# A change to a kernel

A Trainium2 kernel in Tile. Each change is traced through the code before it is run; then its result is given, and at the end why.

## The inputs

From the reference program:

~~~python
kernel_name = 'mk_conv_preact_d2_conv_nchw256_329d81'
~~~

The reference program's inputs, by name, type and shape:

~~~text
x: float32 [4, 256, 48, 48]
L0_conv_conv_w: float32 [256, 256, 3, 3]
L0_conv_conv_b: float32 [256]
L0_conv_bn_gamma: float32 [256]
L0_conv_bn_beta: float32 [256]
L0_conv_bn_mean: float32 [256]
L0_conv_bn_var: float32 [256]
L0_conv_qkv_w: float32 [768, 256]
L0_conv_qkv_b: float32 [768]
L0_conv_proj_w: float32 [256, 256]
L0_conv_proj_b: float32 [256]
L1_conv_W_cat: float32 [45, 256, 3, 3]
L1_conv_W_scale: float32 [256, 1536, 1, 1]
L1_conv_gamma: float32 [256]
L1_conv_beta: float32 [256]
~~~

## The kernel

This version passes the check below. Parts that the changes do not touch are left out, as marked.

~~~python
from contextlib import ExitStack
import concourse.bass as bass
import concourse.tile as tile
from concourse import mybir
from concourse.masks import make_identity
from concourse._compat import with_exitstack
F32 = mybir.dt.float32
F32R = mybir.dt.float32r
AF = mybir.ActivationFunctionType
ALU = mybir.AluOpType
AX = mybir.AxisListType
PSUM = bass.MemoryType.PSUM
B, C, HH, WW = 4, 256, 48, 48
N = HH * WW
P = 128
NH = C // P
HEADS = 8
D = C // HEADS
QS = float(D) ** -0.5
R = 8
CH = R * WW
NCK = N // CH
NT = N // P
TPC = CH // P
GSIZE = C // 32
DILATIONS = (1, 6, 12, 24, 36)
NG = 9 * len(DILATIONS)
EPS = 1e-5
PADW = WW + 2
QC = 512
SAFE = 60.0
DIRECT = (8,)
CATS = 4
PRODS = 5
CONV_B, BN_G, BN_B, BN_M, BN_V, Q_B, K_B, PROJ_B, G1, B1 = range(10)
NVEC = 10
# ... lines 37 to 49 left out
):
    nc = tc.nc
    const = ctx.enter_context(tc.tile_pool(name="const", bufs=1))
    small = ctx.enter_context(tc.tile_pool(name="small", bufs=2))
    vec = const.tile([P, NVEC, NH], F32, tag="vec", name="vec")
    nc.gpsimd.dma_start(out=vec, in_=vecs)
    ident = const.tile([P, P], F32, tag="ident", name="ident")
    make_identity(nc, ident)
    gsum = const.tile([P, P // GSIZE], F32, tag="gsum", name="gsum")
# ... lines 59 to 61 left out
    gmat = const.tile([P, P], F32, tag="gmat", name="gmat")
# ... lines 63 to 68 left out
    )
    def rstd_of(dst, var):
        nc.vector.tensor_scalar(dst, var, EPS, None, ALU.add)
        nc.scalar.activation(dst, dst, AF.Sqrt)
        nc.vector.reciprocal(dst, dst)
    def group_stats(t, psum_tile, pool, tag):
        st = pool.tile([P, NH, NCK, 6], F32, tag="gn_st", name=f"gn_st_{tag}")
        mv = pool.tile([P, NH, 2], F32, tag="gn_mv", name=f"gn_mv_{tag}")
        for h in range(NH):
            for c in range(NCK):
                nc.vector.bn_stats(st[:, h, c, :], t[:, h, c * CH : (c + 1) * CH])
            nc.vector.bn_aggr(mv[:, h, :], st[:, h].rearrange("p c s -> p (c s)"))
        return group_norm_of(mv, psum_tile, pool, tag)
    def group_norm_of(mv, psum_tile, pool, tag):
        mean = pool.tile([P, NH], F32, tag="gn_mean", name=f"gn_mean_{tag}")
        rstd = pool.tile([P, NH], F32, tag="gn_rstd", name=f"gn_rstd_{tag}")
# ... lines 85 to 87 left out
        d2 = pool.tile([P, NH], F32, tag="gn_d2", name=f"gn_d2_{tag}")
# ... lines 89 to 95 left out
    def normalized(pool, tag, name, t, mean, rstd):
        gn = pool.tile([P, NH, PADW * PADW], F32, tag=tag, name=name)
# ... lines 98 to 112 left out
    def window(gn, h, r0, dy, dx):
        return gn[:, h, 1 + r0 + dy : 1 + r0 + dy + R, 1 + dx : 1 + dx + WW]
    def conv_norm(pool, tag):
        bn_s = pool.tile([P, NH], F32, tag="bn_s", name=f"bn_s_{tag}")
        bn_t = pool.tile([P, NH], F32, tag="bn_t", name=f"bn_t_{tag}")
        rstd_of(bn_s, vec[:, BN_V, :])
        nc.vector.tensor_tensor(bn_s, bn_s, vec[:, BN_G, :], ALU.mult)
        nc.vector.tensor_tensor(bn_t, vec[:, CONV_B, :], vec[:, BN_M, :], ALU.subtract)
        nc.vector.tensor_tensor(bn_t, bn_t, bn_s, ALU.mult)
        nc.vector.tensor_tensor(bn_t, bn_t, vec[:, BN_B, :], ALU.add)
        return bn_s, bn_t
    def batch_norm_of(yst, pool, tag):
        ymv = pool.tile([P, NH, 2], F32, tag="ymv", name=f"ymv_{tag}")
        ysc = pool.tile([P, NH], F32, tag="ysc", name=f"ysc_{tag}")
        ysh = pool.tile([P, NH], F32, tag="ysh", name=f"ysh_{tag}")
        for o in range(NH):
            nc.vector.bn_aggr(ymv[:, o, :], yst[:, o].rearrange("p c s -> p (c s)"))
        rstd_of(ysc, ymv[:, :, 1])
        nc.vector.tensor_tensor(ysc, ysc, vec[:, G1, :], ALU.mult)
        nc.vector.tensor_tensor(ysh, ymv[:, :, 0], ysc, ALU.mult)
        nc.vector.tensor_tensor(ysh, vec[:, B1, :], ysh, ALU.subtract)
        return ysc, ysh
    def general():
# ... lines 136 to 138 left out
        with tc.tile_pool(name="g_x", bufs=1) as g_x, tc.tile_pool(
            name="g_s", bufs=2
        ) as g_s, tc.For_i(0, B, 1) as b:
            xt = g_x.tile([P, NH, N], F32, tag="gx", name="gx")
# ... lines 143 to 153 left out
            with tc.tile_pool(name="g_y", bufs=1) as g_y:
                yt = g_y.tile([P, NH, N], F32, tag="gy", name="gy")
                st = g_y.tile([P, NH, NCK, 6], F32, tag="gst", name="gst")
# ... lines 157 to 163 left out
        with tc.tile_pool(name="g_f", bufs=1) as g_f:
            st = g_f.tile([P, B, NH, NCK, 6], F32, tag="gst", name="gst_all")
            for b in range(B):
                nc.sync.dma_start(out=st[:, b], in_=st_d[b])
            sta = g_f.tile([P, NH, B * NCK, 6], F32, tag="gsta", name="gsta")
# ... lines 169 to 171 left out
            for b in range(B):
                yt = g_f.tile([P, NH, N], F32, tag="gy", name=f"gyf_{b}")
                xt = g_f.tile([P, NH, N], F32, tag="gx", name=f"gxf_{b}")
# ... lines 175 to 186 left out
    def general_layer0(xt, g_s):
        with tc.tile_pool(name="g_w0", bufs=1) as w0, tc.tile_pool(
            name="g_act0", bufs=1
        ) as act0, tc.tile_pool(name="g_work0", bufs=2) as work0, tc.tile_pool(
            name="g_ps_s", bufs=3, space=PSUM
        ) as ps_s, tc.tile_pool(name="g_ps_a", bufs=1, space=PSUM) as ps_a:
            wc = w0.tile([P, NH, 9, C], F32, tag="wc", name="g_wc")
            wqkv = w0.tile([P, NH, 3, C], F32, tag="wqkv", name="g_wqkv")
            wp = w0.tile([P, NH, C], F32, tag="wp", name="g_wp")
            vb = w0.tile([P, C], F32, tag="vb", name="g_vb")
# ... lines 197 to 200 left out
            ones = w0.tile([P, D], F32, tag="ones", name="g_ones")
            nc.vector.memset(ones, 1.0)
            neg = w0.tile([P, P], F32, tag="neg", name="g_neg")
            nc.vector.memset(neg, -1.0)
            bn_s, bn_t = conv_norm(w0, "g")
            def ps2(name):
                return ps_s.tile([P, 2, 512], F32, tag="s", name=name)
            mean, rstd = group_stats(xt, lambda: ps2("g_ps_st")[:, 0, :], g_s, "g0")
            gn = normalized(act0, "a", "g_gn", xt, mean, rstd)
            hid = act0.tile([P, NH, N], F32, tag="h", name="g_hid")
# ... lines 211 to 226 left out
            q = act0.tile([P, NH, PADW * PADW], F32, tag="a", name="g_q")
            k_ = act0.tile([P, NH, N], F32, tag="k", name="g_k")
            vT = act0.tile([P, NT, C], F32, tag="v", name="g_vT")
# ... lines 230 to 259 left out
            ao = act0.tile([P, NH, N], F32, tag="h", name="g_ao")
            for g in range(NH):
                for c in range(NCK):
                    cols = slice(c * CH, (c + 1) * CH)
                    mxp = work0.tile([P, TPC, 4, NCK], F32, tag="mxp", name=f"g_mxp_{g}_{c}")
                    mx = work0.tile([P, TPC, 4], F32, tag="mx", name=f"g_mx_{g}_{c}")
# ... lines 266 to 284 left out
                    mxb = work0.tile([P, TPC, P], F32, tag="mxb", name=f"g_mxb_{g}_{c}")
# ... lines 286 to 294 left out
                    mrow = work0.tile([P, CH], F32, tag="mrow", name=f"g_mrow_{g}_{c}")
                    nc.vector.tensor_copy(mrow, pt[:, 0, :CH])
                    num = ps_a.tile([P, 512], F32, tag="num", name=f"g_num_{g}_{c}")
                    den = ps_a.tile([P, 512], F32, tag="den", name=f"g_den_{g}_{c}")
                    for m in range(NT):
                        ps = []
                        for pair in range(2):
# ... lines 302 to 319 left out
                            p = work0.tile(
# ... lines 321 to 335 left out
                    rden = work0.tile([P, CH], F32, tag="rden", name=f"g_rden_{g}_{c}")
# ... lines 337 to 355 left out
    def general_layer1(xt, yt, st, g_s):
        with tc.tile_pool(name="g_w1", bufs=1) as w1, tc.tile_pool(
            name="g_work1", bufs=2
        ) as work1, tc.tile_pool(name="g_ps_1", bufs=1, space=PSUM) as ps_1:
            wcat = w1.tile([P, NH, 9, NG], F32, tag="wcat", name="g_wcat")
            wsc = w1.tile([P, (1 + len(DILATIONS)) * NH, C], F32, tag="wsc", name="g_wsc")
            nc.sync.dma_start(out=wcat, in_=cat_w)
            nc.sync.dma_start(out=wsc, in_=scale_w)
            def misc(name):
                return ps_1.tile([P, 512], F32, tag="misc", name=name, bufs=2)
# ... lines 366 to 368 left out
            for c in range(NCK):
# ... lines 370 to 380 left out
                lg = work1.tile([NG, CH], F32, tag="lw", name=f"g_lg_{c}")
# ... lines 382 to 388 left out
                mx = work1.tile([P, nb], F32, tag="mx1", name=f"g_mx1_{c}")
                nc.vector.tensor_reduce(mx, lt, AX.X, ALU.max)
                e = work1.tile([P, nb, 9], F32, tag="e1", name=f"g_e1_{c}")
# ... lines 392 to 395 left out
                sm = work1.tile([P, nb], F32, tag="sm1", name=f"g_sm1_{c}")
# ... lines 397 to 407 left out
                w = work1.tile([NG, CH], F32, tag="lw", name=f"g_w_{c}")
                nc.scalar.copy(w, pw[:NG, :CH])
                wv = w.rearrange("p (r w) -> p r w", w=WW)
                py = ps_1.tile([P, 2, 512], F32, tag="y", name=f"g_py_{c}")
                def mix(n, rhs):
                    for o in range(NH):
                        for i in range(NH):
                            nc.tensor.matmul(
                                py[:, o, :CH],
                                wsc[:, n * NH + i, o * P : (o + 1) * P],
                                rhs(i),
                                start=(n == 0 and i == 0),
                                stop=(n == len(DILATIONS) and i == NH - 1),
                            )
                mix(0, lambda i: window(gn, i, c * R, 0, 0))
                for n, d in enumerate(DILATIONS):
                    cat = work1.tile([P, NH, CH], F32, tag="cat", name=f"g_cat_{c}_{n}")
# ... lines 425 to 428 left out
                    for sy, sx in taps:
# ... lines 430 to 437 left out
                        pb = ps_1.tile([P, 512], F32, tag="w", name=f"g_wb_{c}_{k}", bufs=2)
# ... lines 439 to 455 left out
                        prod = work1.tile([P, NH, CH], F32, tag="prod", name=f"g_prod_{c}_{k}")
# ... lines 457 to 464 left out
    hsum = const.tile([P, P // D], F32, tag="hsum", name="hsum")
    nc.vector.tensor_reduce(hsum, ident.rearrange("p (g k) -> p g k", k=D), AX.X, ALU.add)
    hmat = const.tile([P, P], F32, tag="hmat", name="hmat")
# ... lines 468 to 471 left out
    bound = const.tile([P, B, NH], F32, tag="bound", name="bound")
    x1_d = tc.dram_tile([B, P, NH, N], F32, name="x1_d")
    y_d = tc.dram_tile([B, P, NH, N], F32, name="y_d")
    with tc.tile_pool(name="w", bufs=1) as wpool, tc.tile_pool(
        name="act", bufs=1
    ) as act, tc.manual_schedule():
        def image_of(src, b):
            return src[b].rearrange("(h p) r w -> p h (r w)", p=P)
        def keep(tag, name):
            return act.tile([P, NH, N], F32, tag=tag, name=name)
# ... lines 482 to 484 left out
        wc = wpool.tile([P, NH, 9, C], F32, tag="wc", name="wc")
        wqkv = wpool.tile([P, NH, 3, C], F32, tag="wqkv", name="wqkv")
        wp = wpool.tile([P, NH, C], F32, tag="wp", name="wp")
        vbc = wpool.tile([P, NH], F32, tag="vbc", name="vbc")
        wcat = wpool.tile([P, NH, 9, NG], F32, tag="wcat", name="wcat")
        wsc = wpool.tile([P, (1 + len(DILATIONS)) * NH, C], F32, tag="wsc", name="wsc")
# ... lines 491 to 494 left out
        nc.gpsimd.dma_start(out=vbc, in_=v_b.rearrange("(h p) -> p h", p=P))
        nc.gpsimd.dma_start(out=wcat, in_=cat_w)
        nc.gpsimd.dma_start(out=wsc, in_=scale_w)
        ones = wpool.tile([P, D], F32, tag="ones", name="ones")
        nc.gpsimd.memset(ones, 1.0)
        pick = wpool.tile([2 * NG, NG], F32R, tag="pick", name="pick")
        nc.vector.tensor_tensor(
            pick, ident[: 2 * NG, :NG], ident[: 2 * NG, NG : 2 * NG], ALU.add
        )
        lgs = [wpool.tile([P, CH], F32, tag=f"lg{j}", name=f"lg{j}") for j in range(2)]
        for lg in lgs:
            nc.gpsimd.memset(lg, 0.0)
        yst = wpool.tile([P, NH, B * NCK, 6], F32, tag="yst", name="yst")
        bn_s, bn_t = conv_norm(wpool, "f")
        pads = []
        for j in range(2):
            t = act.tile([P, NH, PADW * PADW], F32, tag=f"pad{j}", name=f"pad{j}")
# ... lines 512 to 518 left out
        def inside(t, h, r0=0, rows=HH):
            return t[:, h, 1 + r0 : 1 + r0 + rows, 1 : 1 + WW]
        def rows_of(t):
            return t.rearrange("p (r w) -> p r w", w=WW)
        def normalize(dst, src, mean, rstd, h):
            nc.vector.tensor_scalar(
                dst, src, mean[:, h : h + 1], rstd[:, h : h + 1], ALU.subtract, ALU.mult
            )
        class Norm:
            def __init__(self, tag, b):
                self.name = f"{tag}_{b}"
                self.st = small.tile([P, NH, NCK, 6], F32, tag=f"st{tag}", name=f"st{self.name}")
                self.mv = small.tile([P, NH, 2], F32, tag=f"mv{tag}", name=f"mv{self.name}")
            def part(self, h, c, t):
                nc.vector.bn_stats(self.st[:, h, c, :], t)
            def finish(self, psum_tile):
                mean = small.tile([P, NH], F32, tag="gmean", name=f"gmean_{self.name}")
                rstd = small.tile([P, NH], F32, tag="grstd", name=f"grstd_{self.name}")
                d2 = small.tile([P, NH], F32, tag="gd2", name=f"gd2_{self.name}")
# ... lines 538 to 548 left out
                pv = psum_tile(f"pv_{self.name}")
                nc.tensor.matmul(pv[:, :NH], gmat, d2, start=True, stop=True)
                rstd_of(rstd, pv[:, :NH])
                self.mean, self.rstd = mean, rstd
        MM = 27.0 / 16 * CH
        def conv_qkv(b, gn, psum_tile, q, k_, vT, after):
            hid = keep("h", f"hid_{b}")
            for c in range(NCK):
                for o in range(NH):
# ... lines 558 to 569 left out
                    nc.scalar.activation(
                        hid[:, o, c * CH : (c + 1) * CH], pc[:, :CH], AF.Relu,
                        bias=bn_t[:, o : o + 1], scale=bn_s[:, o : o + 1],
                    )
                    yield MM
            for c in range(NCK):
                cols = slice(c * CH, (c + 1) * CH)
                for g in range(NH):
                    for s, dst, bias in ((0, q, Q_B), (1, k_, K_B)):
# ... lines 579 to 587 left out
                        nc.scalar.activation(
                            dst[:, g, cols], pq[:, :CH], AF.Identity, bias=vec[:, bias, g : g + 1]
                        )
                        yield 2 * MM
            qm = small.tile([P, NH], F32, tag="qm", name=f"qm_{b}")
            km = small.tile([P, NH], F32, tag="km", name=f"km_{b}")
            for t in range(0, NT, 2):
                pv = psum_tile(f"pv_{b}_{t}").rearrange("p (s c) -> p s c", s=2)
                for s in range(2):
                    for i in range(NH):
# ... lines 598 to 603 left out
                        )
                nc.scalar.copy(vT[:, t : t + 2, :], pv)
                if t // 2 < 4:
                    dst, src, g = ((qm, q, 0), (qm, q, 1), (km, k_, 0), (km, k_, 1))[t // 2]
                    nc.vector.tensor_reduce(
                        dst[:, g : g + 1], src[:, g, :], AX.X, ALU.max, apply_absolute_value=True
                    )
                if t // 2 == 4:
                    nc.vector.tensor_tensor(qm, qm, km, ALU.mult)
                    nc.vector.tensor_scalar(qm, qm, QS, None, ALU.mult)
                yield 4 * MM * C / CH
            pb = psum_tile(f"pb_{b}")
            nc.tensor.matmul(pb[:, :NH], hmat, qm, start=True, stop=True)
            nc.vector.tensor_copy(bound[:, b, :], pb[:, :NH])
            after()
        CONV_QKV = MM * (NCK * NH * (18 + 4) + NT * 2 * C / CH)
        def attention(b, q, k_, vT, pools, spare, project):
            ps_s, ps_a, work0 = pools
            ao = keep("h", f"ao_{b}")
            units = [(g, q0) for q0 in range(0, N, QC) for g in range(NH)]
            heads = [slice(j * D, (j + 1) * D) for j in range(4)]
            def ps2(name):
                return ps_s.tile([P, 2, 512], F32, tag="s", name=name)
            def scores(u, m):
                g, q0 = units[u]
                n = min(QC, N - q0)
                ss = [ps2(f"se_{b}_{u}_{m}_{pair}") for pair in range(2)]
                for j, r in enumerate(heads):
                    nc.tensor.matmul(
                        ss[j // 2][:, j % 2, :n],
                        k_[r, g, m * P : (m + 1) * P],
                        q[r, g, q0 : q0 + n],
                        start=True,
                        stop=True,
                    )
                ps = []
                for pair in range(2):
                    p = work0.tile(
                        [P, 2, QC], F32, tag=f"p{pair}", name=f"p_{b}_{u}_{m}_{pair}", bufs=3
                    )
                    nc.scalar.activation(p[:, :, :n], ss[pair][:, :, :n], AF.Exp, scale=QS)
                    ps.append(p)
                return ps
            state = {}
            def weigh(u, m, ps):
                g, q0 = units[u]
                n = min(QC, N - q0)
                if m == 0:
                    state[u] = dict(
                        num=ps_a.tile([P, 512], F32, tag="num", name=f"num_{b}_{u}"),
                        acc=work0.tile([P, 4, QC], F32, tag="acc", name=f"acc_{b}_{u}"),
                    )
                st = state[u]
                for j, r in enumerate(heads):
                    nc.tensor.matmul(
                        st["num"][r, :n],
                        vT[:, m, g * P + j * D : g * P + (j + 1) * D],
                        ps[j // 2][:, j % 2, :n],
                        start=(m == 0),
                        stop=(m == NT - 1),
                    )
                if m in DIRECT:
                    if m == DIRECT[0]:
                        st["den"] = ps_a.tile([P, 512], F32, tag="den", name=f"den_{b}_{u}")
                    sums(u, [p[:, jj, :n] for p in ps for jj in range(2)], m == DIRECT[0], False)
                elif m == 0:
                    st["first"] = ps
                else:
                    for pair in range(2):
                        a = st["acc"][:, 2 * pair : 2 * pair + 2, :n]
                        other = st["first"][pair][:, :, :n] if m == 1 else a
                        nc.vector.tensor_tensor(a, other, ps[pair][:, :, :n], ALU.add)
                if m == NT - 1:
                    st["out"] = work0.tile([P, QC], F32, tag="out", name=f"no_{b}_{u}")
                    nc.vector.tensor_copy(st["out"][:, :n], st["num"][:, :n])
            def sums(u, rhs, start, stop):
                for j, r in enumerate(heads):
                    nc.tensor.matmul(state[u]["den"][r, : rhs[j].shape[1]], ones, rhs[j],
                                     start=start, stop=stop)
            def close(u):
                g, q0 = units[u]
                n = min(QC, N - q0)
                st = state[u]
                sums(u, [st["acc"][:, j, :n] for j in range(4)], False, True)
                t = work0.tile([P, QC], F32, tag="rden", name=f"rt_{b}_{u}", bufs=1)
                nc.vector.transpose(t[:, :n], st["den"][:, :n])
                rc = work0.tile([P, QC // D], F32, tag="rc", name=f"rc_{b}_{u}")
                nc.vector.reciprocal(
                    rc[:, : n // D], t[:, :n].rearrange("p (k d) -> p k d", d=D)[:, :, 0]
                )
                nc.vector.transpose(
                    t[:, :n].rearrange("p (k d) -> p k d", d=D),
                    rc[:, : n // D].unsqueeze(2).to_broadcast([P, n // D, D]),
                )
                nc.vector.tensor_tensor(
                    ao[:, g, q0 : q0 + n], st["out"][:, :n], t[:, :n], ALU.mult
                )
                state.pop(u)
            steps = [(u, m) for u in range(len(units)) for m in range(NT)]
            prev = None
            chunk = 0
            for i, (u, m) in enumerate(steps):
                ps = scores(u, m)
                if prev is not None:
                    weigh(*steps[i - 1], prev)
                prev = ps
                if m == 2 and u:
                    close(u - 1)
                if m == 6 and u % NH == 0:
                    while (chunk + 1) * CH <= units[u][1]:
                        project(chunk, ao, ps2(f"pp_{b}_{chunk}"))
                        chunk += 1
                if m > 4 and u > 1 and spare:
                    spare.pop(0)(ps_a)
            while spare:
                spare.pop(0)(ps_a)
            weigh(*steps[-1], prev)
            close(len(units) - 1)
            return ao, chunk
        def project(b, c, ao, pp, norm):
            t = pads[b % 2]
            for o in range(NH):
                for g in range(NH):
                    nc.tensor.matmul(
                        pp[:, o, :CH],
                        wp[:, g, o * P : (o + 1) * P],
                        ao[:, g, c * CH : (c + 1) * CH],
                        start=(g == 0),
                        stop=(g == NH - 1),
                    )
                x1 = inside(t, o, c * R, R)
                nc.vector.scalar_tensor_tensor(
                    out=x1, in0=rows_of(pp[:, o, :CH]), scalar=pbias[:, o : o + 1], in1=x1,
                    op0=ALU.add, op1=ALU.add,
                )
                norm.part(o, c, x1)
                nc.sync.dma_start(
                    out=rows_of(x1_d[b, :, o, c * CH : (c + 1) * CH]), in_=x1
                )
        def taps_of(c, n):
            d = DILATIONS[n]
            moves = [(0, 0)] + [
                (sy, sx) for sy in (-1, 0, 1) for sx in (-1, 0, 1) if sy or sx
            ]
            for sy, sx in moves:
                oy, ox = sy * d, sx * d
                y0, y1 = max(c * R, -oy), min(c * R + R, HH - oy)
                x0, x1 = max(0, -ox), min(WW, WW - ox)
                if y0 < y1 and x0 < x1:
                    yield 9 * n + 3 * (sy + 1) + sx + 1, oy, ox, y0, y1, x0, x1
        def spread(taps, own):
            rest = [(n, i) for n in taps if n not in own for i in range(len(taps[n]))]
            mine = [(n, i) for n in taps if n in own for i in range(len(taps[n]))]
            both = [((i + 0.5) / len(t), t[i]) for t in (rest, mine) for i in range(len(t))]
            return [t for _, t in sorted(both)]
        TAP_ELEMENTS = sum(
# ... lines 760 to 764 left out
        def dynamic_filters(b, ao, chunk, norm, other, pools):
# ... lines 766 to 768 left out
            def misc(name):
                return ps_m.tile([P, 512], F32, tag="misc", name=name)
            def run(ns):
                while ns > 0:
                    got = next(other, None)
                    if got is None:
                        return
                    spent[0] += got
                    ns -= got
            def weights(c):
                pg = misc(f"pg_{b}_{c}")
                for i in range(NH):
                    for k in range(9):
                        for s in range(2):
                            nc.tensor.matmul(
                                pg[64 * s : 64 * s + NG, :CH],
                                wcat[:, i, k, :],
                                window(gn, i, (c + s) * R, k // 3 - 1, k % 3 - 1),
                                start=(i == 0 and k == 0),
                                stop=(i == NH - 1 and k == 8),
                            )
                        yield MM
                lg = lgs[(c // 2) % 2]
                for s in range(2):
                    nc.scalar.copy(lg[64 * s : 64 * s + NG, :], pg[64 * s : 64 * s + NG, :CH])
                yield 0
                pt = misc(f"pt1_{b}_{c}")
# ... lines 796 to 801 left out
                e = work1.tile([P, 2 * TPC, NG], F32, tag="e1", name=f"e1_{b}_{c}", bufs=1)
# ... lines 803 to 805 left out
                mx = small.tile([P, nb], F32, tag="mx1", name=f"mx1_{b}_{c}")
# ... lines 807 to 814 left out
                sm = small.tile([P, nb], F32, tag="sm1", name=f"sm1_{b}_{c}")
# ... lines 816 to 821 left out
                parts = work1.tile(
                    [P, 2 * TPC, 2, NG], F32, tag="parts", name=f"parts_{b}_{c}", bufs=1
                )
                head = work1.tile([P, 2 * TPC, NG], F32R, tag="head", name=f"head_{b}_{c}", bufs=1)
                yield 0
                nc.vector.tensor_copy(head, e)
                nc.vector.tensor_copy(parts[:, :, 0, :], head.bitcast(F32))
                yield 0
                nc.vector.tensor_tensor(parts[:, :, 1, :], e, parts[:, :, 0, :], ALU.subtract)
                yield 0
                out = []
                for s in range(2):
# ... lines 834 to 840 left out
                    w = work1.tile([2 * NG, CH], F32R, tag="w", name=f"w_{b}_{c + s}", bufs=4)
                    nc.scalar.copy(w, pw[: 2 * NG, :CH])
                    out.append(w)
                    yield 0
                ready[c], ready[c + 1] = out
            ready = {}
            GUIDE = 2 * NCK // 2 * 9 * MM
            run(6000)
            while chunk < NCK:
                project(b, chunk, ao, ps_y.tile([P, 2, 512], F32, tag="y", name=f"pp_{b}_{chunk}"), norm)
                chunk += 1
            run(3000)
            for _ in norm.finish(misc):
                run(1500)
            for h in range(NH):
                normalize(inside(gn, h), inside(gn, h), norm.mean, norm.rstd, h)
                run(2000)
            for got in weights(0):
                if not got:
                    run(1000)
            mixes = NCK * (1 + len(DILATIONS)) * NH * NH * MM
            left = (CONV_QKV - spent[0]) if other is not None else 0.0
            rate = (max(left, 0.0) + GUIDE * (NCK // 2 - 1) * 2 / NCK + mixes) / TAP_ELEMENTS
            queue = []
            tap = 0
# ... lines 866 to 884 left out
            def mix(c, n, o, rhs, last=False):
                def go():
                    if n == 0 and o == 0:
                        py[c] = ps_y.tile([P, 2, 512], F32, tag="y", name=f"py_{b}_{c}")
# ... lines 889 to 896 left out
                    if last and o == NH - 1:
                        done(c)
                    return NH * MM
                return go
            def done(c):
                cols = slice(c * CH, (c + 1) * CH)
                yc = work1.tile([P, NH, CH], F32, tag="y", name=f"y_{b}_{c}")
                nc.scalar.copy(yc, py.pop(c)[:, :, :CH])
                for o in range(NH):
                    nc.vector.bn_stats(yst[:, o, b * NCK + c, :], yc[:, o, :])
                nc.sync.dma_start(out=y_d[b, :, :, cols], in_=yc)
            py = {}
            pace = [0.0, 0]
            STEPS = 36.0
            for c in range(NCK):
                if b == B - 1 and c == 1:
                    for bb, (ty, tx) in enumerate(again):
                        nc.sync.dma_start(out=ty[:, :, :N], in_=y_d[bb])
                        nc.sync.dma_start(out=tx[:, :, :N], in_=x1_d[bb])
# ... lines 916 to 927 left out
                for n, at in order:
                    k, oy, ox, y0, y1, x0, x1 = taps[n][at]
                    if at == 0:
                        cat = work1.tile(
# ... lines 932 to 934 left out
                        if n in own:
                            acc = ps_c.tile(
# ... lines 937 to 943 left out
                    pw = ps_w.tile([P, 512], F32, tag="w", name=f"wb_{b}_{c}_{k}")
# ... lines 945 to 960 left out
                    else:
                        prod = work1.tile(
# ... lines 963 to 993 left out
        pbias = wpool.tile([P, NH], F32, tag="pbias", name="pbias")
        norm0 = Norm("n0", 0)
        for h in range(NH):
            for c in range(NCK):
                norm0.part(h, c, x_first[:, h, c * CH : (c + 1) * CH])
        xs_next = []
        def stats_of(b, pool):
            norm = Norm("n0", b)
            for c in range(NCK):
                t = pool.tile([P, NH, CH], F32, tag="y", name=f"xst_{b}_{c}")
                nc.sync.dma_start(out=t, in_=image_of(x, b)[:, :, c * CH : (c + 1) * CH])
                for h in range(NH):
                    norm.part(h, c, t[:, h, :])
            return norm
        def merged(gen, at, work):
            total = 0.0
            for got in gen:
                total += got
                if work is not None and total > at:
                    work()
                    work = None
                yield got
        for b in range(B + 1):
            with tc.tile_pool(name=f"work1_{b}", bufs=2) as work1, tc.tile_pool(
                name=f"ps_c_{b}", bufs=2, space=PSUM
            ) as ps_c, tc.tile_pool(name=f"ps_w_{b}", bufs=3, space=PSUM) as ps_w, tc.tile_pool(
                name=f"ps_y_{b}", bufs=1, space=PSUM
            ) as ps_y, tc.tile_pool(name=f"ps_m_{b}", bufs=1, space=PSUM) as ps_m:
                def psc(name):
                    return ps_c.tile([P, 512], F32, tag="c", name=name)
                other = iter(())
                if b < B:
                    if b == 0:
                        for _ in norm0.finish(psc):
                            pass
                        for h in range(NH):
                            normalize(inside(pads[0], h), rows_of(x_first[:, h, :]), norm0.mean,
                                      norm0.rstd, h)
                    q, k_ = keep("q", f"q_{b}"), keep("k", f"k_{b}")
                    vT = act.tile([P, NT, C], F32, tag="v", name=f"vT_{b}")
                    norms = {}
                    def prepare(b=b, work1=work1):
                        if b + 1 < B:
                            norms[b + 1] = stats_of(b + 1, work1)
                    other = merged(
                        conv_qkv(b, pads[b % 2], psc, q, k_, vT, lambda: None), 40000.0, prepare
                    )
                if b == 0:
                    for _ in other:
                        pass
                    pb0 = psc("pb0")
# ... lines 1045 to 1051 left out
                else:
                    if b == B:
                        again = [
                            (keep("q", "y_0"), keep("k", "x1_0")),
                            (act.tile([P, NH, N], F32, tag="v", name="y_1"), pad_0),
                            (wpool.tile([P, NH, N], F32, tag="wc", name="y_2"), keep("h", "x1_2")),
# ... lines 1058 to 1061 left out
            def load_pad(b):
                for h in range(NH):
                    nc.sync.dma_start(
                        out=inside(pads[b % 2], h), in_=x[b, h * P : (h + 1) * P]
                    )
            load_pad(b)
            spare = []
            if b + 1 < B:
                load_pad(b + 1)
                nn = norms[b + 1]
                fin = [None]
                def step(ps_a, nn=nn, fin=fin, b=b):
                    if fin[0] is None:
                        fin[0] = nn.finish(
                            lambda name: ps_a.tile([P, 512], F32, tag="den", name=name)
                        )
                    next(fin[0], None)
                def piece(h, r0, b=b, nn=nn):
                    t = inside(pads[(b + 1) % 2], h, r0, R)
                    return lambda ps_a: normalize(t, t, nn.mean, nn.rstd, h)
                spare = [("den", step)] * 3 + [
                    ("any", piece(h, r0)) for h in range(NH) for r0 in range(0, HH, R)
                ]
            norm1 = Norm("n1", b)
            with tc.tile_pool(name=f"work0_{b}", bufs=2) as work0, tc.tile_pool(
                name=f"ps_s_{b}", bufs=3, space=PSUM
            ) as ps_s, tc.tile_pool(name=f"ps_a_{b}", bufs=1, space=PSUM) as ps_a:
# ... lines 1089 to 1093 left out
        with tc.tile_pool(name="last", bufs=1) as last:
            t = [last.tile([P, NH, N], F32, tag=f"last{j}", name=f"last{j}") for j in range(2)]
# ... lines 1096 to 1109 left out
    def unsafe():
        with tc.tile_pool(name="flag", bufs=1) as fp, tc.tile_pool(
            name="ps_f", bufs=1, space=PSUM
        ) as ps_f:
            okay = fp.tile([P, B * NH], F32, tag="okay", name="okay")
# ... lines 1115 to 1117 left out
            ones = fp.tile([P, 1], F32, tag="ones", name="flag_ones")
            nc.vector.memset(ones, 1.0)
            pf = ps_f.tile([P, 512], F32, tag="f", name="pf")
            nc.tensor.matmul(pf[:1, : B * NH], ones, okay, start=True, stop=True)
            count = fp.tile([1, 1], F32, tag="count", name="count")
            nc.vector.tensor_reduce(count, pf[:1, : B * NH], AX.X, ALU.add)
            flag = fp.tile([1, 1], mybir.dt.int32, tag="flag", name="flag")
# ... lines 1125 to 1144 left out
):
# ... lines 1146 to 1148 left out
    def halves(w):
        w = np.asarray(w)
        w = w.reshape(w.shape[0] // P, P, *w.shape[1:])
        return np.ascontiguousarray(np.swapaxes(w, 0, 1))
    def conv_weight(w):
        w = np.asarray(w)
        return halves(w.reshape(w.shape[0], w.shape[1], 9).transpose(1, 2, 0))
# ... lines 1156 to 1180 left out
    args = [
        nc.dram_tensor(f"in_{n}", a.shape, mybir.dt.from_np(a.dtype), kind="ExternalInput").ap()
        for n, a in arrays.items()
    ]
    args.append(nc.dram_tensor("out", (B, C, HH, WW), F32, kind="ExternalOutput").ap())
# ... lines 1186 to 1190 left out
~~~

## The check

Each version is built for the chip and then run in the instruction-level simulator with its race detector on. The run must end, and the outputs must be finite and agree with the reference within bounds. A version can fail by a data race, a semaphore race, a deadlock, NaN or inf, wrong values, a read of memory that it has not written, or a refusal by the build. The simulator fills memory that was never written with NaN and refuses most reads of bytes that still belong to an earlier tile. Tile gives a tile its slot at its first write; tiles of one tag take their slots in the order in which the code first writes them, while other ready work may be reordered; a deadlock over slots is found when the kernel is built. The race detector takes semaphore waits and drains, with what follows from them, as order. Queue order serves between TensorE's matmuls and transposes, except in the row-tile case below; on another engine it does not order a compute instruction's write after an earlier compute instruction's read, whatever the distance. It also counts as data races, when nothing orders them, two engines on one PSUM bank and 32-partition quadrant, reads included; two matmuls from different row tiles of one tiling mode into one bank and quadrant; and two Pool instructions in which different Q7 cores both read or both write the same 16 partitions, the cores being counted from each operand's start partition. A wait on an engine's compute instruction covers its earlier compute instructions. Most reads of SBUF or PSUM bytes last written under another tensor's name are refused, padding included.

## Change 1, to the kernel above

~~~diff
--- before.py
+++ after.py
@@ -29,7 +29,7 @@
 PADW = WW + 2
 QC = 512
 SAFE = 60.0
-DIRECT = (8,)
+DIRECT = (5, 11)
 CATS = 4
 PRODS = 5
 CONV_B, BN_G, BN_B, BN_M, BN_V, Q_B, K_B, PROJ_B, G1, B1 = range(10)
@@ -550,6 +550,10 @@
                 nc.tensor.matmul(pv[:, :NH], gmat, d2, start=True, stop=True)
                 rstd_of(rstd, pv[:, :NH])
                 self.mean, self.rstd = mean, rstd
+                self.shift = small.tile([P, NH], F32, tag="gshift", name=f"gshift_{self.name}")
+                nc.vector.scalar_tensor_tensor(
+                    out=self.shift, in0=mean, scalar=-1.0, in1=rstd, op0=ALU.mult, op1=ALU.mult
+                )
         MM = 27.0 / 16 * CH
         def conv_qkv(b, gn, psum_tile, q, k_, vT, after):
             hid = keep("h", f"hid_{b}")
@@ -572,6 +576,8 @@
                         bias=bn_t[:, o : o + 1], scale=bn_s[:, o : o + 1],
                     )
                     yield MM
+            part = small.tile([P, 2, NH, NCK], F32, tag="qkpart", name=f"qkpart_{b}")
+            top = small.tile([P, 2, NH], F32, tag="qktop", name=f"qktop_{b}")
             for c in range(NCK):
                 cols = slice(c * CH, (c + 1) * CH)
                 for g in range(NH):
@@ -588,9 +594,11 @@
                         nc.scalar.activation(
                             dst[:, g, cols], pq[:, :CH], AF.Identity, bias=vec[:, bias, g : g + 1]
                         )
+                        nc.vector.tensor_reduce(
+                            part[:, s, g, c : c + 1], dst[:, g, cols], AX.X, ALU.max,
+                            apply_absolute_value=True,
+                        )
                         yield 2 * MM
-            qm = small.tile([P, NH], F32, tag="qm", name=f"qm_{b}")
-            km = small.tile([P, NH], F32, tag="km", name=f"km_{b}")
             for t in range(0, NT, 2):
                 pv = psum_tile(f"pv_{b}_{t}").rearrange("p (s c) -> p s c", s=2)
                 for s in range(2):
@@ -603,102 +611,93 @@
                             stop=(i == NH - 1),
                         )
                 nc.scalar.copy(vT[:, t : t + 2, :], pv)
-                if t // 2 < 4:
-                    dst, src, g = ((qm, q, 0), (qm, q, 1), (km, k_, 0), (km, k_, 1))[t // 2]
-                    nc.vector.tensor_reduce(
-                        dst[:, g : g + 1], src[:, g, :], AX.X, ALU.max, apply_absolute_value=True
-                    )
-                if t // 2 == 4:
-                    nc.vector.tensor_tensor(qm, qm, km, ALU.mult)
-                    nc.vector.tensor_scalar(qm, qm, QS, None, ALU.mult)
+                if t == 0:
+                    nc.vector.tensor_reduce(top, part, AX.X, ALU.max)
+                    nc.vector.tensor_tensor(top[:, 0], top[:, 0], top[:, 1], ALU.mult)
+                    nc.vector.tensor_scalar(top[:, 0], top[:, 0], QS, None, ALU.mult)
                 yield 4 * MM * C / CH
             pb = psum_tile(f"pb_{b}")
-            nc.tensor.matmul(pb[:, :NH], hmat, qm, start=True, stop=True)
+            nc.tensor.matmul(pb[:, :NH], hmat, top[:, 0], start=True, stop=True)
             nc.vector.tensor_copy(bound[:, b, :], pb[:, :NH])
             after()
         CONV_QKV = MM * (NCK * NH * (18 + 4) + NT * 2 * C / CH)
         def attention(b, q, k_, vT, pools, spare, project):
             ps_s, ps_a, work0 = pools
             ao = keep("h", f"ao_{b}")
-            units = [(g, q0) for q0 in range(0, N, QC) for g in range(NH)]
+            whole, rest = N // QC * QC, N % QC
+            units = [[(g, q0, QC, 0)] for q0 in range(0, whole, QC) for g in range(NH)]
+            units.append([(g, whole, rest, g * rest) for g in range(NH)])
+            assert NH * rest == QC
             heads = [slice(j * D, (j + 1) * D) for j in range(4)]
             def ps2(name):
                 return ps_s.tile([P, 2, 512], F32, tag="s", name=name)
             def scores(u, m):
-                g, q0 = units[u]
-                n = min(QC, N - q0)
                 ss = [ps2(f"se_{b}_{u}_{m}_{pair}") for pair in range(2)]
-                for j, r in enumerate(heads):
-                    nc.tensor.matmul(
-                        ss[j // 2][:, j % 2, :n],
-                        k_[r, g, m * P : (m + 1) * P],
-                        q[r, g, q0 : q0 + n],
-                        start=True,
-                        stop=True,
-                    )
-                ps = []
+                for g, q0, n, at in units[u]:
+                    for j, r in enumerate(heads):
+                        nc.tensor.matmul(
+                            ss[j // 2][:, j % 2, at : at + n],
+                            k_[r, g, m * P : (m + 1) * P],
+                            q[r, g, q0 : q0 + n],
+                            start=True,
+                            stop=True,
+                        )
+                p = work0.tile([P, 4, QC], F32, tag="p", name=f"p_{b}_{u}_{m}", bufs=3)
                 for pair in range(2):
-                    p = work0.tile(
-                        [P, 2, QC], F32, tag=f"p{pair}", name=f"p_{b}_{u}_{m}_{pair}", bufs=3
-                    )
-                    nc.scalar.activation(p[:, :, :n], ss[pair][:, :, :n], AF.Exp, scale=QS)
-                    ps.append(p)
-                return ps
+                    nc.scalar.activation(
+                        p[:, 2 * pair : 2 * pair + 2, :], ss[pair], AF.Exp, scale=QS
+                    )
+                return p
             state = {}
-            def weigh(u, m, ps):
-                g, q0 = units[u]
-                n = min(QC, N - q0)
+            def weigh(u, m, p):
                 if m == 0:
                     state[u] = dict(
                         num=ps_a.tile([P, 512], F32, tag="num", name=f"num_{b}_{u}"),
                         acc=work0.tile([P, 4, QC], F32, tag="acc", name=f"acc_{b}_{u}"),
                     )
                 st = state[u]
-                for j, r in enumerate(heads):
-                    nc.tensor.matmul(
-                        st["num"][r, :n],
-                        vT[:, m, g * P + j * D : g * P + (j + 1) * D],
-                        ps[j // 2][:, j % 2, :n],
-                        start=(m == 0),
-                        stop=(m == NT - 1),
-                    )
+                for i, (g, q0, n, at) in enumerate(units[u]):
+                    for j, r in enumerate(heads):
+                        nc.tensor.matmul(
+                            st["num"][r, at : at + n],
+                            vT[:, m, g * P + j * D : g * P + (j + 1) * D],
+                            p[:, j, at : at + n],
+                            start=(m == 0 and i == 0),
+                            stop=(m == NT - 1),
+                        )
                 if m in DIRECT:
                     if m == DIRECT[0]:
                         st["den"] = ps_a.tile([P, 512], F32, tag="den", name=f"den_{b}_{u}")
-                    sums(u, [p[:, jj, :n] for p in ps for jj in range(2)], m == DIRECT[0], False)
+                    sums(u, p, m == DIRECT[0], False)
                 elif m == 0:
-                    st["first"] = ps
+                    st["first"] = p
                 else:
-                    for pair in range(2):
-                        a = st["acc"][:, 2 * pair : 2 * pair + 2, :n]
-                        other = st["first"][pair][:, :, :n] if m == 1 else a
-                        nc.vector.tensor_tensor(a, other, ps[pair][:, :, :n], ALU.add)
+                    other = st["first"] if m == 1 else st["acc"]
+                    nc.vector.tensor_tensor(st["acc"], other, p, ALU.add)
                 if m == NT - 1:
                     st["out"] = work0.tile([P, QC], F32, tag="out", name=f"no_{b}_{u}")
-                    nc.vector.tensor_copy(st["out"][:, :n], st["num"][:, :n])
+                    nc.scalar.copy(st["out"], st["num"])
             def sums(u, rhs, start, stop):
                 for j, r in enumerate(heads):
-                    nc.tensor.matmul(state[u]["den"][r, : rhs[j].shape[1]], ones, rhs[j],
-                                     start=start, stop=stop)
+                    nc.tensor.matmul(
+                        state[u]["den"][r, :], ones, rhs[:, j, :], start=start, stop=stop
+                    )
             def close(u):
-                g, q0 = units[u]
-                n = min(QC, N - q0)
-                st = state[u]
-                sums(u, [st["acc"][:, j, :n] for j in range(4)], False, True)
+                sums(u, state[u]["acc"], False, True)
+                st = state.pop(u)
                 t = work0.tile([P, QC], F32, tag="rden", name=f"rt_{b}_{u}", bufs=1)
-                nc.vector.transpose(t[:, :n], st["den"][:, :n])
+                nc.vector.transpose(t, st["den"])
                 rc = work0.tile([P, QC // D], F32, tag="rc", name=f"rc_{b}_{u}")
-                nc.vector.reciprocal(
-                    rc[:, : n // D], t[:, :n].rearrange("p (k d) -> p k d", d=D)[:, :, 0]
+                nc.vector.reciprocal(rc, t.rearrange("p (k d) -> p k d", d=D)[:, :, 0])
+                nc.vector.transpose(
+                    t.rearrange("p (k d) -> p k d", d=D),
+                    rc.unsqueeze(2).to_broadcast([P, QC // D, D]),
                 )
-                nc.vector.transpose(
-                    t[:, :n].rearrange("p (k d) -> p k d", d=D),
-                    rc[:, : n // D].unsqueeze(2).to_broadcast([P, n // D, D]),
-                )
-                nc.vector.tensor_tensor(
-                    ao[:, g, q0 : q0 + n], st["out"][:, :n], t[:, :n], ALU.mult
-                )
-                state.pop(u)
+                for g, q0, n, at in units[u]:
+                    nc.vector.tensor_tensor(
+                        ao[:, g, q0 : q0 + n], st["out"][:, at : at + n], t[:, at : at + n],
+                        ALU.mult,
+                    )
             steps = [(u, m) for u in range(len(units)) for m in range(NT)]
             prev = None
             chunk = 0
@@ -710,7 +709,7 @@
                 if m == 2 and u:
                     close(u - 1)
                 if m == 6 and u % NH == 0:
-                    while (chunk + 1) * CH <= units[u][1]:
+                    while (chunk + 1) * CH <= units[u][0][1]:
                         project(chunk, ao, ps2(f"pp_{b}_{chunk}"))
                         chunk += 1
                 if m > 4 and u > 1 and spare:
@@ -731,6 +730,7 @@
                         start=(g == 0),
                         stop=(g == NH - 1),
                     )
+            for o in range(NH):
                 x1 = inside(t, o, c * R, R)
                 nc.vector.scalar_tensor_tensor(
                     out=x1, in0=rows_of(pp[:, o, :CH]), scalar=pbias[:, o : o + 1], in1=x1,
@@ -787,10 +787,12 @@
                                 start=(i == 0 and k == 0),
                                 stop=(i == NH - 1 and k == 8),
                             )
-                        yield MM
+                        if k % 3 == 2:
+                            yield 3 * MM
                 lg = lgs[(c // 2) % 2]
                 for s in range(2):
                     nc.scalar.copy(lg[64 * s : 64 * s + NG, :], pg[64 * s : 64 * s + NG, :CH])
+                yield 0
                 yield 0
                 pt = misc(f"pt1_{b}_{c}")
                 for t in range(TPC):
@@ -828,7 +830,8 @@
                 nc.vector.tensor_copy(parts[:, :, 0, :], head.bitcast(F32))
                 yield 0
                 nc.vector.tensor_tensor(parts[:, :, 1, :], e, parts[:, :, 0, :], ALU.subtract)
-                yield 0
+                for _ in range(3):
+                    yield 0
                 out = []
                 for s in range(2):
                     pw = misc(f"pw_{b}_{c + s}")
@@ -845,7 +848,7 @@
                 ready[c], ready[c + 1] = out
             ready = {}
             GUIDE = 2 * NCK // 2 * 9 * MM
-            run(6000)
+            run(3500)
             while chunk < NCK:
                 project(b, chunk, ao, ps_y.tile([P, 2, 512], F32, tag="y", name=f"pp_{b}_{chunk}"), norm)
                 chunk += 1
@@ -857,9 +860,9 @@
                 run(2000)
             for got in weights(0):
                 if not got:
-                    run(1000)
+                    run(1300)
             mixes = NCK * (1 + len(DILATIONS)) * NH * NH * MM
-            left = (CONV_QKV - spent[0]) if other is not None else 0.0
+            left = (CONV_QKV - spent[0] - 9000.0) if other is not None else 0.0
             rate = (max(left, 0.0) + GUIDE * (NCK // 2 - 1) * 2 / NCK + mixes) / TAP_ELEMENTS
             queue = []
             tap = 0
@@ -900,14 +903,14 @@
                 return go
             def done(c):
                 cols = slice(c * CH, (c + 1) * CH)
-                yc = work1.tile([P, NH, CH], F32, tag="y", name=f"y_{b}_{c}")
+                yc = work1.tile([P, NH, CH], F32, tag="y", name=f"y_{b}_{c}", bufs=3)
                 nc.scalar.copy(yc, py.pop(c)[:, :, :CH])
                 for o in range(NH):
                     nc.vector.bn_stats(yst[:, o, b * NCK + c, :], yc[:, o, :])
                 nc.sync.dma_start(out=y_d[b, :, :, cols], in_=yc)
             py = {}
             pace = [0.0, 0]
-            STEPS = 36.0
+            STEPS = 24.0
             for c in range(NCK):
                 if b == B - 1 and c == 1:
                     for bb, (ty, tx) in enumerate(again):
@@ -996,23 +999,30 @@
         for h in range(NH):
             for c in range(NCK):
                 norm0.part(h, c, x_first[:, h, c * CH : (c + 1) * CH])
-        xs_next = []
-        def stats_of(b, pool):
-            norm = Norm("n0", b)
+        def stats_of(b, pool, norm):
+            def load(c):
+                t = pool.tile([P, NH, CH], F32, tag="y", name=f"xst_{b}_{c}", bufs=3)
+                nc.sync.dma_start(out=t, in_=image_of(x, b)[:, :, c * CH : (c + 1) * CH])
+                return t
+            ahead = load(0)
+            yield
             for c in range(NCK):
-                t = pool.tile([P, NH, CH], F32, tag="y", name=f"xst_{b}_{c}")
-                nc.sync.dma_start(out=t, in_=image_of(x, b)[:, :, c * CH : (c + 1) * CH])
+                t = ahead
+                if c + 1 < NCK:
+                    ahead = load(c + 1)
                 for h in range(NH):
                     norm.part(h, c, t[:, h, :])
-            return norm
-        def merged(gen, at, work):
+                    yield
+        def merged(gen, at, every, work):
             total = 0.0
             for got in gen:
                 total += got
-                if work is not None and total > at:
-                    work()
-                    work = None
+                if total > at:
+                    next(work, None)
+                    at += every
                 yield got
+            for _ in work:
+                pass
         for b in range(B + 1):
             with tc.tile_pool(name=f"work1_{b}", bufs=2) as work1, tc.tile_pool(
                 name=f"ps_c_{b}", bufs=2, space=PSUM
@@ -1031,12 +1041,13 @@
                                       norm0.rstd, h)
                     q, k_ = keep("q", f"q_{b}"), keep("k", f"k_{b}")
                     vT = act.tile([P, NT, C], F32, tag="v", name=f"vT_{b}")
-                    norms = {}
-                    def prepare(b=b, work1=work1):
-                        if b + 1 < B:
-                            norms[b + 1] = stats_of(b + 1, work1)
+                    nn, stats = None, iter(())
+                    if b + 1 < B:
+                        nn = Norm("n0", b + 1)
+                        stats = stats_of(b + 1, work1, nn)
                     other = merged(
-                        conv_qkv(b, pads[b % 2], psc, q, k_, vT, lambda: None), 40000.0, prepare
+                        conv_qkv(b, pads[b % 2], psc, q, k_, vT, lambda: None), 40000.0, 6000.0,
+                        stats,
                     )
                 if b == 0:
                     for _ in other:
@@ -1068,7 +1079,6 @@
             spare = []
             if b + 1 < B:
                 load_pad(b + 1)
-                nn = norms[b + 1]
                 fin = [None]
                 def step(ps_a, nn=nn, fin=fin, b=b):
                     if fin[0] is None:
@@ -1078,7 +1088,9 @@
                     next(fin[0], None)
                 def piece(h, r0, b=b, nn=nn):
                     t = inside(pads[(b + 1) % 2], h, r0, R)
-                    return lambda ps_a: normalize(t, t, nn.mean, nn.rstd, h)
+                    return lambda ps_a: nc.scalar.activation(
+                        t, t, AF.Identity, bias=nn.shift[:, h : h + 1], scale=nn.rstd[:, h : h + 1]
+                    )
                 spare = [("den", step)] * 3 + [
                     ("any", piece(h, r0)) for h in range(NH) for r0 in range(0, HH, R)
                 ]
~~~

### Trace

1. The hunks, in order.
- `DIRECT` goes from `(8,)` to `(5, 11)`: this moves the steps that write the `den` bank.
- `finish` gains `self.shift` (`small`, tag `gshift`, [P, 2]).
- `conv_qkv`: `part` and `top` replace `qm` and `km`, and `hmat` multiplies `top[:, 0]`.
- `attention`: there are 9 units instead of 10, the last packing both g at 256 columns each. `p` is one [P, 4, QC] tile with bufs=3, and `num` is copied out on ScalarE.
- `close` and `sums` use whole tiles, and the `project` test uses `units[u][0][1]`.
- `project`: the matmuls of both o come before the VectorE work.
- `weights`, `run`, `left` and `STEPS`: pacing. Tag `y` gets bufs=3.
- `stats_of` and `merged`: the loads of the next image become a generator.
- `piece`: a ScalarE activation with `shift` and `rstd`.

2. Shapes of the units. N = 2304, so `whole` = 2048 and `rest` = 256, and `NH * rest == QC` holds (512). Units 0..7 carry q0 = 0, 0, 512, 512, ..., 1536, 1536. Unit 8 carries (0, 2048, 256, 0) and (1, 2048, 256, 256). Every column of `ao` is written once.

3. Do the packed matmuls lose data in `num`? `start=(m == 0 and i == 0)`: for i = 0 each head j clears the bits of its own quadrant over the bank and writes columns 0:256. For i = 1 the start is off and columns 256:512 have clear bits, so the write overwrites, as the Trainium skill states for a matmul without `first_mm`. By the bits, later m accumulate in both halves. In `scores`, each j has its own bank, and the second `start=True` clears bits but not data. Both writers of a bank are the same row tile.

4. Are the sums complete? m = 0 is kept as `first`, and m = 1 adds it to p in `acc`. m = 5 and 11 go straight to `den` (start at 5, none at 11), and the others add to `acc`. `close` adds `acc` into `den`. Each m counts once. The slot of `p` for m = 0 is last read at trip 2, when three `p` tiles exist; bufs=3 covers that.

5. `top`: `part` [P, 2, NH, NCK] is filled for every s, g, c by the loop before `if t == 0`. Reducing X gives [P, 2, NH]. `top[:, 0]` is q times k times QS, as before. Every byte is written before it is read.

6. When is `project` called? At u = 2, m = 6 the bound is 512; units 0 and 1 are closed, the second at u = 2, m = 2. At u = 8 the bound is 2048, which gives 5 chunks; the sixth waits for `dynamic_filters`, after `close(len(units) - 1)`. This is sound.

7. The `den` slot. `ps_a` has bufs=1, and tag `den` is used by two writers: `st["den"]` in `weigh`, and the spare steps through `lambda name: ps_a.tile([P, 512], F32, tag="den", name=name)`. Before the change, `weigh(u, 8)` ran at the trip for m = 9. The spare work starts at `if m > 4 and u > 1 and spare`, so the three `step` calls took trips m = 5, 6, 7 of u = 2. They fell after `close(1)` at m = 2 and before the new `den` at m = 9, so the slot was free for them.

8. The same trips after the change, b = 0, u = 2.
- m = 2: `close(1)` reads `den_0_1`, and the slot becomes free.
- m = 5: `weigh(2, 4)` touches no `den`. The first `step` starts `finish` and runs to its first yield; any tile it takes there fits.
- m = 6: `weigh(2, 5)` writes `den_0_2` by `sums(u, p, m == DIRECT[0], False)`. The second `step` follows in the same trip.
- m = 7: the third `step`.

`den_0_2` is used again by `weigh(2, 11)` at trip m = 12 and by `close(2)` at u = 3, m = 2. Until the transpose in `close(2)` has read it, the slot is held.

9. Does a later `step` really take a `den` tile? Part of `finish` is left out, but it is used through `next(fin[0], None)`, so it is a generator. Its printed end has no yield, so the yields lie in the left-out lines before `pv = psum_tile(f"pv_{self.name}")`. Hence `pv` is taken at the second `next` or later, that is at m = 6 or 7 and after `den_0_2`. The order of `spare` puts the three `step` entries first. The call lines that unwrap its pairs are left out, but `spare.pop(0)(ps_a)` is printed.

10. What does `nc.tensor.matmul(pv[:, :NH], gmat, d2, ...)` wait for? It waits for the release of `den_0_2`, whose last TensorE writers, the `sums` of m = 11 and of `close(2)`, are written later on the same engine. The code sits under `tc.manual_schedule()`. If the written order of each engine is kept, `pv` blocks the TensorE queue ahead of the matmuls that must run to free its slot. That is a closed cycle. Could a reordering save it? `close(2)` does not need `pv`, so free reordering could; a manual schedule, and the hand placement of all this work, speak against it.

11. Remaining places. `shift` is written in `finish` after `rstd`, and `piece` reads `nn.shift` only when called, after the steps. Its activation takes [P, 1] bias and scale in SBUF, which is legal. `scalar_tensor_tensor` with both [P, NH] inputs at partition 0 is legal. In `stats_of`, at most two `xst` tiles are held, and the third `y` slot serves `yc`. At b = 0, `for _ in other` finishes the statistics before attention. `nc.scalar.copy(st["out"], st["num"])` reads PSUM after the last matmul through a tracked dependency.

12. Weighing. Arithmetic, bits and new operands hold. The one fault found is the bufs=1 slot of `den`, wanted by `pv` while `den_0_2` is still open, at the first image's unit 2. The expected result is a deadlock over that slot, reported by the build; the remaining doubt is how strictly the manual schedule keeps the order.

Verdict before the run: it deadlocks (chance of passing: 9 in 100).

### Result

The version deadlocked.

~~~text
DeadlockException: Deadlock detected!
Tile pm_n0_1_1320 (needed by I-1321, InstMatmult from kernel.py::543) is waiting for a slot of tag 'den' of pool 'ps_a_0' (bufs=1); all of that tag's slots are held by den_0_2_1304.
If the tiles on a line above must be live at the same time, raise bufs= for their tag or give some of them another tag.
  line 1198, in kernel: with tile.TileContext(nc) as tc:
~~~

## Why change 1 failed

Another version passed the same check. Against the failing version (the hunks that bear on the fault; 4 others are left out):

~~~diff
--- before.py
+++ after.py
@@ -712,7 +718,7 @@
                     while (chunk + 1) * CH <= units[u][0][1]:
                         project(chunk, ao, ps2(f"pp_{b}_{chunk}"))
                         chunk += 1
-                if m > 4 and u > 1 and spare:
+                if m > 2 and u > 1 and spare:
                     spare.pop(0)(ps_a)
             while spare:
                 spare.pop(0)(ps_a)
~~~

The message says that `pm_n0_1` waits for the one slot of tag 'den' in `ps_a_0`, held by `den_0_2`. Two writers share that tag. One is `st["den"]`, written in `weigh` at `m == DIRECT[0]`. The other is the norm of the next image, whose `step` passes `ps_a.tile([P, 512], F32, tag="den", name=name)` to `finish`.

`weigh` runs one trip behind `scores`. With `DIRECT = (8,)`, `den_0_2` would be first written at trip m = 9 of unit 2. The `if m > 4 and u > 1 and spare` test puts the three `step` calls at m = 5, 6 and 7, so the slot was free for them after `close(1)` at m = 2. With `DIRECT = (5, 11)`, `den_0_2` is written at m = 6, before that trip's `step`. It stays held until `close(2)` reads it at m = 2 of unit 3. The later-written matmul of `pm_n0_1` needs the slot, and the `sums` of m = 11 and of `close(2)` that must run before it is freed are written after it. Under `tc.manual_schedule()` nothing moved them forward.

In the repair, `if m > 2 and u > 1 and spare` puts the steps at m = 3, 4 and 5, all before m = 6. That cures the overlap. The rule of one slot and its holder comes from the message, the order from the code.

On a chip. The build stops while the instructions are being ordered, so no program exists and nothing reaches a chip.

The trace in hindsight. The cause was right; steps 7 and 8 decided it. One false detail is which tile waits. Step 10 says "`pv` blocks the TensorE queue" and step 12 "wanted by `pv`"; the message names `pm_n0_1`, allocated in the left-out lines of `finish`. Step 9 reasoned from `pv` and those lines; the tag and the trips hold regardless. Recounted: the steps fall at m = 5, 6, 7; `den_0_2` moves from m = 9 to m = 6. The result settles the doubt of step 10: no reordering rescued the slot. The passing version keeps `DIRECT = (5, 11)` and has no such fault, its steps ending at m = 5.

To carry over. When a change moves the first write of a tile with bufs=1, list every other writer of that tag, hand-placed side work included, and recount by trip whether each still finishes before that write or starts only after the tile's last read.
